# A change to a kernel

A Trainium2 kernel in raw Bass. Each change is traced through the code before it is run; then its result is given, and at the end why.

## The kernel

This version passes the check below. Parts that the changes do not touch are left out, as marked.

~~~python
import math
from contextlib import ExitStack
import concourse.bass as bass
from concourse import mybir
F32 = mybir.dt.float32
BF16 = mybir.dt.bfloat16
F16 = mybir.dt.float16
I32 = mybir.dt.int32
ALU = mybir.AluOpType
ACT = mybir.ActivationFunctionType
AX_X = mybir.AxisListType.X
RMAX = bass.bass_isa.ReduceOp.max
P = 128
TPG = 4
GPC = 4
TPC = TPG * GPC
SPC = 2
TPS = TPC // SPC
SW = 76
TWIN = 11
UT = 11
UPP = 8
DVE_TILES = (5,)
CPP = 5
UW = 104
D3 = 96
RANGES = 3
HR = 33
HB = 14
KR = 5
OHS = P + 2
LR = 15
GB = 14
SLACK = 40
WIDE = 512
D = 32
MUL = 8
HID = 64
WN = 4 * MUL * MUL
DM = 8 * MUL
ALPHA = 0.25
C110 = 1.0 / 3.0 ** 0.5
SI_SCALE = 1.0 / MUL ** 0.5
EPS = 1e-5
def gnn_program(nc, x_d, src_d, dst_d, first_d, efT_d, sh_d, w1_d, b1_d, w2_d, si_d, out_d):
    n_out = out_d.shape[0]
    NPAD = x_d.shape[0]
    NP = NPAD // P
    CHUNKS = src_d.shape[0]
    TILES = CHUNKS * TPC
    GROUPS = CHUNKS * GPC
    WIDES = -(-(n_out + SW) // WIDE)
    SUMW = WIDES * WIDE
    NC = P
    SKIPS = -(-NP * D // WIDE)
    PAIRS = CHUNKS // 2
    PT = CPP * TPC + UPP * UT
    PATTERNS = -(-TILES // PT)
    U = PATTERNS * UPP
    DT = U * UT
    CG = (TILES - DT) // TPC
    LAST = TILES - UPP * UT
    REGULAR = (PATTERNS - 1) * PT
    RW = HR * TWIN
    LW = -(-RANGES * RW // 4) * 4
    RISE = n_out / CHUNKS
    NG = NP // GB
    HBS = NP // HB
    SPLITS = 2
    SC = NP // SPLITS
    SHARES = UT - 1
    HPC = GPC // 2
# ... lines 73 to 75 left out
    def dve_evicts(i):
        return len(DVE_TILES) * (i // UT) + sum(t < i % UT for t in DVE_TILES)
    def act_evicts(i):
        return i - dve_evicts(i)
    def chunk_tile(n):
        return n // CPP * PT + n % CPP * TPC
    def unit_tile(u):
        return (u // UPP * PT + CPP * TPC if u < U - UPP else LAST) + u % UPP * UT
    SRC_LOADS = sum(1 + (unit_tile(n * UPP) % TPC != 0) + ((unit_tile(n * UPP) + UPP * UT) % TPC != 0)
                    for n in range(PATTERNS))
    def chunk_turn(n):
        return U * (n + 1) // CG
    def chunks_of(u):
        return [n for n in range(CG) if chunk_turn(n) == u]
    def last_chunk_of(g):
        return CHUNKS - 1 if g == NG - 1 else min(CHUNKS - 1, math.ceil((GB * P * (g + 1) + SLACK) / RISE) - 1)
    def turn_of(g):
        tiles = TPC * (last_chunk_of(g) + 1)
        unit = max(u for u in range(U) if unit_tile(u) < tiles)
        chunk = max(n for n in range(CG) if chunk_tile(n) < tiles)
        return max(unit + 2, chunk_turn(chunk) + 1)
    groups_at = {turn_of(g): g for g in range(NG)}
    assert len(groups_at) == NG
    def tile_of(slot):
        return slot // 2 + slot % 2 * TPS
    def slot_of(tile):
        return tile % TPS * 2 + tile // TPS
    def counted_tiles(row):
        return (row[:, 0:REGULAR].rearrange("p (n q) -> p n q", q=PT)[:, :, CPP * TPC:PT], row[:, LAST:TILES])
    def counted_places(t):
        return t[:, 0:DT - UPP * UT].rearrange("p (n q) -> p n q", q=UPP * UT), t[:, DT - UPP * UT:DT]
    ctx = ExitStack()
    with ctx:
        def sb(name, shape, dt=F32):
            return ctx.enter_context(nc.sbuf_tensor(name, shape, dt))
        def sem(name):
            return ctx.enter_context(nc.semaphore(name))
        y_d = nc.dram_tensor("scaled_x_table", (NPAD, D), F32).ap()
        x1_d = nc.dram_tensor("x1_table", (NPAD, D), F32).ap()
        x_sb = sb("x_sb", [P, NP, D])
        CW = HR * RANGES * P // 2
        room = [sb(f"room{k}", [P, CW]) for k in range(2)]
        z_sb, q_sb = (t[:, 0:NC * D].rearrange("p (c f) -> p c f", f=D) for t in room)
# ... lines 119 to 121 left out
        root = sb("root", [P, NP])
        dinv = sb("dinv", [P, NP])
        mean = sb("mean", [P, NP])
        var = sb("var", [P, NP])
        std = sb("std", [P, NP])
        x1T = [t[:, NC * D + TILES:NC * D + TILES + WIDE] for t in room]
        z_row = sb("z_row", [P, GB, D])
        z_sq = sb("z_sq", [P, GB, D])
# ... lines 130 to 148 left out
        lane_f = sb("lane_f", [P, WIDE])
# ... lines 150 to 166 left out
        sh = [sb(f"sh{k}", [P, TPC, 4]) for k in range(2)]
# ... lines 168 to 173 left out
        def staged(at, shape):
            size = 1
            for d in shape:
                size *= d
            names = "abc"[:len(shape)]
            return stage[:, at:at + size].rearrange(f"p ({' '.join(names)}) -> p {' '.join(names)}",
                                                    **dict(zip(names, shape)))
# ... lines 181 to 188 left out
        near_lanes = sb("near_lanes", [P, LW], F16)
# ... lines 190 to 213 left out
        blocks = q_sb[:, 0:NP, :]
# ... lines 215 to 222 left out
        ps = ctx.enter_context(nc.psum_tensor("ps", [P, 8, 512], F32))
        ps_w = [ps[:, 2 * b:2 * b + 2, :].rearrange("p a (t n) -> p (a t) n", t=2) for b in range(2)]
        ps_h2 = ps[:, 4, :]
        ps_bank = [[ps[:, 2 * b + m, :] for m in range(2)] for b in range(2)]
        ps_pair = ps[:, 6, 0:SPC * SW].rearrange("p (s w) -> p s w", s=SPC)
        ps_xt, ps_si = ps[:, 4, :], ps[:, 0, :]
        ps_mlane = [ps[:, 5 + 2 * b, 0:SW] for b in range(2)]
        ps_sh = [ps[:, 5 + 2 * b, 128:128 + 4 * TPC].rearrange("p (t m) -> p t m", m=4) for b in range(2)]
        ps_sum = [ps[0:m, 7 - l, 0:SPC * SW].rearrange("p (s w) -> p s w", s=SPC) for l, m in enumerate((D, DM))]
        ps_rows = [ps[:, 7 - l, 0:GB * D] for l in range(2)]
        ps_wide = [ps[0:m, 7 - l, :] for l, m in enumerate((D, DM))]
        ps_ring = [ps[:, RANGES * b:RANGES * (b + 1), 0:RW] for b in range(2)]
        ps_dense = ps[:, 6, 0:D3]
        ps_unit = ps[0:D3, 7, 0:UW]
        ps_pos = ps[:, 7, P:P + U]
        ps_low = ps[:, 7, 0:P]
# ... lines 239 to 278 left out
        s_mlane = sem("s_mlane")
        s_shp = sem("s_shp")
# ... lines 281 to 289 left out
        s_dacc = sem("s_dacc")
# ... lines 291 to 297 left out
        s_edge = [sem(f"s_edge{k}") for k in range(2)]
# ... lines 299 to 301 left out
        s_acc = [sem(f"s_acc{l}") for l in range(2)]
# ... lines 303 to 306 left out
        s_tr = [sem(f"s_tr{l}") for l in range(2)]
        s_ld = [sem(f"s_ld{l}") for l in range(2)]
        s_node = [sem(f"s_node{l}") for l in range(2)]
        s_last = [sem(f"s_last{l}") for l in range(2)]
        s_var = [sem(f"s_var{l}") for l in range(2)]
# ... lines 312 to 323 left out
        s_ft = sem("s_ft")
        s_prod = sem("s_prod")
        s_red = sem("s_red")
        s_msg = sem("s_msg")
        s_out = sem("s_out")
        def blocks_of(t, g):
            return t[:, g * GB:(g + 1) * GB, :]
        x_flat = x_sb[:].rearrange("p h f -> p (h f)")
        def skip_pieces(q):
            return [(c, min(P, NP * D - c)) for c in range(q * WIDE, min(NP * D, (q + 1) * WIDE), P)]
        block = ctx.enter_context(nc.Block())
        rows_at = {last_chunk_of(g) + 3: g for g in range(NG - 1)}
# ... lines 336 to 390 left out
            def load_edges(n):
                k = n % 2
                if n >= 2:
                    sp.wait_ge(s_msg, 2 * (n - 1))
                sp.dma_start(efT[k][:], efT_d[n]).then_inc(s_edge[k], 16)
                sp.dma_start(sh[k][:], sh_d[n]).then_inc(s_edge[k], 16)
# ... lines 397 to 442 left out
            def place(made, cols, base, pattern):
                pool.wait_ge(s_pool_c, made)
                pool.affine_select(out=places[:, cols], in_=places[:, cols], compare_op=ALU.not_equal, fill=1.0, base=base,
                                   pattern=pattern, channel_multiplier=1).then_inc(s_pool_c, 1)
# ... lines 447 to 493 left out
        def _(act):
            def clear_sums(layer):
                act.activation(sumT[layer], zero_b[0:sumT[layer].shape[0], 0:1].to_broadcast([sumT[layer].shape[0], SUMW]),
                               ACT.Copy).then_inc(s_zero, 1)
# ... lines 498 to 514 left out
            def middle_part():
                act.wait_ge(s_rest, 1)
                act.activation(table[:, :, D:2 * D], blocks, ACT.Copy).then_inc(s_mid_part, 1)
            def evict(u, t):
                i = u * UT + t
                act.wait_ge(s_count, i + 1)
                if t == 0 and u == 1:
                    act.wait_ge(s_low_part, 1)
                elif t == 0 and u >= 2:
                    act.wait_ge(s_evict, act_evicts(UT * (u - 1)))
                    act.wait_ge(s_apply, u - 1)
                act.activation(counts[u % 2][:, :, t * TWIN:(t + 1) * TWIN].rearrange("p (r h) w -> p r h w", r=RANGES),
                               ps_ring[i % 2].rearrange("p r (h w) -> p r h w", w=TWIN),
                               ACT.Copy).then_inc(s_evict, 1)
            def take_rows(u):
                act.wait_ge(s_apply, u + 1)
                if u >= 1:
                    act.wait_ge(s_placed, u)
                    act.wait_ge(s_dsb, u)
                act.activation(rows_u[:], ps_dense, ACT.Copy).then_inc(s_dsb, 1)
            def deviations(layer, g):
                cut = slice(g * GB, (g + 1) * GB)
                act.wait_ge(s_var[layer], g + 1)
                act.activation(std[:, cut], var[:, cut], ACT.Sqrt, bias=eps[:], scale=1.0 / D).then_inc(s_std[layer], 1)
            def all_deviations(layer):
                act.wait_ge(s_last[layer], 1)
                act.wait_ge(s_std[layer], NG - 1)
                act.activation(std[:], var[:], ACT.Sqrt, bias=eps[:], scale=1.0 / D).then_inc(s_std[layer], 1)
# ... lines 543 to 553 left out
            all_deviations(0)
            act.wait_ge(s_tr[0], NG)
            clear_sums(1)
            for q in range(SKIPS):
                parts_of = skip_pieces(q)
                act.wait_ge(s_xt, q + 1)
                act.activation(x1T[q % 2][0:parts_of[-1][1], 0:P * len(parts_of)], ps_xt[0:parts_of[-1][1], 0:P * len(parts_of)],
                               ACT.Copy).then_inc(s_xtc, 1)
                act.wait_ge(s_si, q + 1)
                if q == 0:
                    act.wait_ge(s_table[1], 16 * NG)
                a, b = parts_of[0][0], sum(parts_of[-1])
                act.activation(x_flat[:, a:b], ps_si[:, 0:b - a], ACT.Copy).then_inc(s_sic, 1)
            def rectify(q):
                act.wait_ge(s_h, q + 1)
                if q >= 2:
                    act.wait_ge(s_w, 2 * (q - 1))
                act.activation(hT[q % 2][:], ps_h2, ACT.Relu, bias=b1[:]).then_inc(s_relu, 1)
            def scalars(n):
                k = n % 2
                act.wait_ge(s_g[1][k], 16 * TPC * (n // 2 + 1))
                if n >= 2:
                    act.wait_ge(s_prod, 2 * GPC * (n - 1))
                act.activation(feat[k][:, :, 0::2, :], xg[k][:, :, 0:MUL].unsqueeze(2).to_broadcast([P, TPC, 2, MUL]),
                               ACT.Copy).then_inc(s_scal, 1)
                act.activation(vec[k][:].rearrange("p t m i -> p t i m"),
                               xg[k][:, :, MUL:D].rearrange("p t (i m) -> p t i m", m=3), ACT.Copy).then_inc(s_scal, 1)
            def harmonics(n):
                k = n % 2
                act.wait_ge(s_edge[k], 32 * (n // 2) + 32)
                if n >= 2:
                    act.wait_ge(s_msg, 2 * (n - 1))
                act.activation(ps_sh[k].rearrange("p (t q) m -> p t q m", q=SPC),
                               sh[k][:].rearrange("p (q t) m -> p t q m", q=SPC), ACT.Copy).then_inc(s_shp, 1)
            act.wait_ge(s_win, 128)
            act.wait_ge(s_w2x, 11)
            act.wait_ge(s_b2, 9)
            act.wait_ge(s_mlane, 2)
            harmonics(0)
            late = {n + 1: g for n, g in rows_at.items()}
            for n in range(CHUNKS):
                rectify(HPC * n)
                scalars(n)
                if n + 1 < CHUNKS:
                    harmonics(n + 1)
                rectify(HPC * n + 1)
                if n in late:
                    deviations(1, late[n])
            all_deviations(1)
        @block.tensor
        def _(pe):
# ... lines 605 to 609 left out
            for n in range(CHUNKS):
# ... lines 611 to 615 left out
                if n % 4 == 3:
                    mm.then_inc(s_tmm, 1)
            pe.wait_ge(s_near, 1)
            all_near = pe.value_load(near[0:1, 0:1], min_val=0, max_val=1)
# ... lines 620 to 639 left out
            def wait_sums_bank():
                if chunks_in[0]:
                    pe.wait_ge(s_acc[0], SPC * chunks_in[0])
                if units_in[0]:
                    pe.wait_ge(s_dacc, units_in[0])
                if groups_out[0]:
                    pe.wait_ge(s_ld[0], groups_out[0])
            def window_sums(n):
                k = n % 2
                pe.wait_ge(s_g[0][k], 16 * TPC * (n // 2 + 1))
                pe.wait_ge(s_oh[0], n + 1)
                wait_sums_bank()
                chunks_in[0] += 1
                for t in range(TPC):
                    mm = pe.matmul(ps_sum[0][:, t // TPS, :], xg[k][:, t, :], oh[0][k][:, t, :],
                                   start=(t % TPS == 0), stop=(t % TPS == TPS - 1))
                mm.then_inc(s_sum[0], 1)
            def message_sums(n, tiles=range(TPS)):
                k = n % 2
                if tiles[0] == 0:
                    pe.wait_ge(s_msg, 2 * n + 2)
                    pe.wait_ge(s_oh[1], n + 1)
                    if n >= 1:
                        pe.wait_ge(s_acc[1], SPC * n)
                for t in tiles:
                    mm = pe.matmul(ps_pair, msg[k][:, SPC * t:SPC * (t + 1), :].rearrange("p s f -> p (s f)"), oh[1][k][:, t::TPS, :],
                                   start=(t == 0), stop=(t == TPS - 1))
                if tiles[-1] == TPS - 1:
                    mm.then_inc(s_sum[1], 1)
            def wide_sums(layer, rows, n, landed):
                HALVES = TPC // 2
                with pe.Fori(0, WIDES) as v:
                    if layer == 0:
                        pe.wait_ge(*landed)
                    else:
                        pe.wait_ge(s_msg, 2 * n + 2)
                    for m in range(HALVES):
                        pe.wait_ge(s_woh[layer], n * (WIDES * HALVES) + v * HALVES + m + 1)
                        for t in range(2):
                            row = 2 * m + t if layer == 0 else slot_of(2 * m + t)
                            mm = pe.matmul(ps_wide[layer], rows[:, row, :], wide_oh[layer][:, t, :],
                                           start=(m == 0 and t == 0), stop=(m == HALVES - 1 and t == 1))
                        mm.then_inc(s_wmm[layer], 1)
                pe.wait_ge(s_wmm[layer], (n + 1) * (WIDES * HALVES) + 1)
                pe.sem_inc(s_sum[layer], 1)
            def sums_to_rows(layer, g, gathered, dense):
                pe.wait_ge(s_acc[layer], SPC * gathered)
                if layer == 0:
                    pe.wait_ge(s_dacc, dense)
                    groups_out[0] += 1
                if g >= 1:
                    pe.wait_ge(s_ld[layer], g)
                for b in range(GB):
                    col = (g * GB + b) * P
                    mm = pe.matmul(ps_rows[layer][:, b * D:(b + 1) * D], sumT[layer][:, col:col + P],
                                   parts[0:D3, :] if layer == 0 else places[:], start=True, stop=True)
                mm.then_inc(s_tr[layer], 1)
            def count_tile(i):
                pe.wait_ge(s_spread, i + 1)
                if i >= 2:
                    if (i - 2) % UT in DVE_TILES:
                        pe.wait_ge(s_evict_d, dve_evicts(i - 1))
                    else:
                        pe.wait_ge(s_evict, act_evicts(i - 1))
                for r in range(RANGES):
                    mm = pe.matmul(ps_ring[i % 2][:, r, :], ohlow[:, i % LR, 0:P], spread[i % KR][:, r * RW:(r + 1) * RW],
                                   start=True, stop=True)
                mm.then_inc(s_count, 1)
            def apply_counts(u, share):
                if share == 0:
# ... lines 710 to 719 left out
                if share == SHARES - 1:
                    mm.then_inc(s_apply, 1)
            def place_unit(u):
                pe.wait_ge(s_dsb, u + 1)
                pe.wait_ge(s_place, u + 1)
                wait_sums_bank()
                units_in[0] += 1
                pe.matmul(ps_unit, rows_u[:], place_u[:], start=True, stop=True).then_inc(s_placed, 1)
# ... lines 728 to 740 left out
            def pick_rows(tile):
                pe.wait_ge(s_ohs, tile * 2 + 3)
                pe.matmul(ps_low, ohlow[:, 0, 0:P], ident_b[:], start=True, stop=True).then_inc(s_turned, 1)
                pe.wait_ge(s_turnedc, tile + 1)
                for j in range(HBS):
                    if j >= 4:
                        pe.wait_ge(s_pick, tile * (2 * HBS) + 2 * (j - 4) + 1)
                    for v in range(3):
                        mm = pe.matmul(ps_piece[j], ohlowT, table[:, j * HB:(j + 1) * HB, v * D:(v + 1) * D],
                                       start=(v == 0), stop=(v == 2))
                    mm.then_inc(s_piece, 1)
# ... lines 752 to 784 left out
            for q in range(SKIPS):
# ... lines 786 to 793 left out
                for b, (c, w) in enumerate(skip_pieces(q)):
                    mm = pe.matmul(ps_si[:, b * P:b * P + w], x1T[q % 2][0:w, b * P:(b + 1) * P], si[0:w, 0:w],
                                   start=True, stop=True)
                mm.then_inc(s_si, 1)
            pe.wait_ge(s_sic, SKIPS)
            def hidden_pair(n, k, m, edges, first):
                if m == 0:
                    pe.wait_ge(s_edge[k], edges)
                if not first:
                    pe.wait_ge(s_relu, HPC * n + m)
                pe.matmul(ps_h2, w1[:, 2 * m:2 * m + 2, :].rearrange("p g h -> p (g h)"), efT[k][:],
                          start=True, stop=True).then_inc(s_h, 1)
            def weights(n, j, first=False):
                if not first:
                    pe.wait_ge(s_prod, 2 * (GPC * n + j - 1))
                for v in range(2):
                    pe.matmul(ps_bank[j % 2][v], ones_b[:],
                              b2p[:].rearrange("p h f -> p (h f)"), start=True, stop=False)
                pe.wait_ge(s_relu, HPC * n + j // 2 + 1)
                for v in range(2):
                    t = j % 2 * 2 + v
                    mm = pe.matmul(ps_bank[j % 2][v], hT[j // 2][:, t * P:(t + 1) * P],
                                   w2t[:].rearrange("p h c o i -> p (h c o i)"), start=False, stop=True)
                mm.then_inc(s_w, 1)
            def message_rows(n):
                return msg[n % 2]
            def chunk(n, k, edges, at, sums, done=None, pieces=1):
                hidden_pair(n, k, 0, edges, at == 0)
                weights(n, 0, at == 0)
                weights(n, 1, at == 0)
                hidden_pair(n, k, 1, edges, False)
                if done is not None:
                    sums_to_rows(1, done, n - 1, 0)
                elif at and pieces == 2:
                    sums(n - 1, range(0, TPS // 2))
                weights(n, 2)
                weights(n, 3)
                if done is not None:
                    pe.wait_ge(s_ld[1], done + 1)
                    sums(n - 1)
                elif at and pieces == 2:
                    sums(n - 1, range(TPS // 2, TPS))
                elif at:
                    sums(n - 1)
            with pe.If(all_near == 1):
                for n in range(CHUNKS):
                    chunk(n, n % 2, 32 * (n // 2) + 32, n,
                          message_sums, rows_at.get(n), 2)
                message_sums(CHUNKS - 1)
                sums_to_rows(1, NG - 1, CHUNKS, 0)
            with pe.Else():
                for k in range(2):
                    chunk(k, k, 32, k, lambda m: wide_sums(1, message_rows(m), m, None))
                with pe.Fori(1, PAIRS) as i:
# ... lines 848 to 853 left out
        def _(dve):
            steps = [0]
            def step(ins):
                steps[0] += 1
                ins.then_inc(s_dve_c, 1)
                dve.wait_ge(s_dve_c, steps[0])
# ... lines 860 to 862 left out
            dve.tensor_tensor(rel_b[:].rearrange("p (m t) -> p m t", t=TPS), dst_i[:].rearrange("p (m t) -> p m t", t=TPS),
                              first_of.to_broadcast([P, CHUNKS * SPC, TPS]), ALU.subtract).then_inc(s_rel, 1)
            dve.wait_ge(s_pool_c, 1)
            step(dve.tensor_copy(lane_f[:], lane_i[:]))
            step(dve.tensor_copy(lane[:], lane_f[:, 0:NC].unsqueeze(2).to_broadcast([P, NC, TPC])))
            dve.wait_ge(s_rel, 2)
            def tile_one_hots(i):
                if i >= 4:
                    dve.wait_ge(s_tmm, i - 3)
                dve.tensor_tensor(oht[:, i % 4],
                                  rel_tile[:, 4 * TPC * i:4 * TPC * (i + 1)].rearrange("p (n t) -> p n t", t=TPC).unsqueeze(
                                      2).to_broadcast([P, 4, TWIN, TPC]),
                                  lane[:, 0:TWIN, :].unsqueeze(1).to_broadcast([P, 4, TWIN, TPC]),
                                  ALU.is_equal).then_inc(s_toh, 1)
# ... lines 877 to 917 left out
            def halves(t, k):
                return t[:, 2048 * k:2048 * (k + 1)].rearrange("p (c t) -> p c t", t=TPC)
            def degree_one_hots(i, k, n):
                cols = slice(n * TPC, n * TPC + TPC) if isinstance(n, int) else bass.ds(n * TPC, TPC)
                for v, m, oht in ((hi, NP, ohhi), (lo, NC, ohlo)):
                    dve.tensor_tensor(halves(oht, k)[:, 0:m, :], v[:, cols].unsqueeze(1).to_broadcast([P, m, TPC]),
                                      lane[:, 0:m, :], ALU.is_equal).then_inc(s_doh, 1)
# ... lines 925 to 1024 left out
            def tiles(t, first, count):
                if isinstance(first, int):
                    return t[:, first:first + count]
                return t[:, bass.ds(first, count)]
            def one_hots(layer, n):
                k = n % 2
                if n >= 2:
                    dve.wait_ge(s_sum[layer], n - 1)
                a = chunk_tile(n) if layer == 0 else n * TPC
                spans_of = near_lanes[:, 0:SW] if layer == 0 else ps_mlane[k]
                if layer == 1:
                    dve.wait_ge(s_shp, n + 1)
                dve.tensor_tensor(oh[layer][k], rel_b[:, a:a + TPC].unsqueeze(2).to_broadcast([P, TPC, SW]),
                                  spans_of.unsqueeze(1).to_broadcast([P, TPC, SW]),
                                  ALU.is_equal).then_inc(s_oh[layer], 1)
            def load_bases(tile):
                at = tile // TPG
                _, found = nc.values_load_multi_w_load_instructions(
                    first_i[0:1, at:at + GPC], engines=[mybir.EngineType.DVE], min_val=0, max_val=n_out,
                    skip_runtime_bounds_check_because="the first edges of spans point to nodes 0 to n_out, the padding's")
                return found[::GPC // SPC]
            def add_sums(n, bases):
                dve.wait_ge(s_sum[1], n + 1)
                if n:
                    dve.wait_ge(s_acc[1], SPC * n)
                for v in range(SPC):
                    at = bass.ds(bases[v], SW)
                    part = slice(v * DM, (v + 1) * DM)
                    dve.tensor_tensor(sumT_all[part, at], sumT_all[part, at], ps_pair[part, v, :],
                                      ALU.add).then_inc(s_acc[1], 1)
            def add_wide_sums(layer, n, reduced=None, of=None):
                HALVES = TPC // 2
                dsts, first = (dst_f, n * TPC) if of is None else of
                chain = (1 + 2 * WIDES) * n
                if layer == 1:
                    dve.wait_ge(s_red, reduced)
                dve.wait_ge(s_wadd[layer], chain)
                dve.tensor_copy(wide_lane, lane_f[:]).then_inc(s_wadd[layer], 1)
                with dve.Fori(0, WIDES) as v:
                    dve.wait_ge(s_wadd[layer], chain + 2 * v + 1)
                    for m in range(HALVES):
                        made = n * (WIDES * HALVES) + v * HALVES + m
                        dve.wait_ge(s_wmm[layer], made + 1)
                        dve.tensor_tensor(wide_oh[layer], tiles(dsts, first + 2 * m, 2).unsqueeze(2).to_broadcast([P, 2, WIDE]),
                                          wide_lane.unsqueeze(1).to_broadcast([P, 2, WIDE]),
                                          ALU.is_equal).then_inc(s_woh[layer], 1)
                    dve.wait_ge(s_woh[layer], made + 1)
                    dve.tensor_scalar(wide_lane, wide_lane, float(WIDE), None,
                                      ALU.add).then_inc(s_wadd[layer], 1)
                    dve.wait_ge(s_wmm[layer], made + 2)
                    at = bass.ds(v * WIDE, WIDE)
                    dve.tensor_tensor(sumT_all[0:(D, DM)[layer], at], sumT_all[0:(D, DM)[layer], at], ps_wide[layer], ALU.add).then_inc(s_wadd[layer], 1)
                dve.wait_ge(s_wadd[layer], chain + 2 * WIDES + 1)
                dve.sem_inc(s_acc[layer], SPC)
            def link(layer, ins):
                links[layer] += 1
                ins.then_inc(s_node[layer], 1)
                return links[layer]
            links = [0, 0]
            def spread_over(t, g):
                return t[:, g * GB:(g + 1) * GB].unsqueeze(2).to_broadcast([P, GB, D])
            def fetch_rows(layer, g, z):
                dve.wait_ge(s_tr[layer], g + 1)
                rows = ps_rows[layer].rearrange("p (h f) -> p h f", f=D)
                if layer == 0:
                    dve.tensor_tensor(z, rows, spread_over(dinv, g), ALU.mult).then_inc(s_ld[0], 1)
                    dve.wait_ge(s_ld[0], g + 1)
                    dve.wait_ge(s_node[0], link(0, dve.tensor_tensor(z, z, blocks_of(x_sb, g), ALU.add)))
                else:
                    dve.wait_ge(s_sic, SKIPS)
                    dve.tensor_tensor(z, rows, blocks_of(x_sb, g), ALU.add).then_inc(s_ld[1], 1)
            def centre(layer, g, z):
                cols = slice(g * GB, (g + 1) * GB)
                if layer == 1:
                    dve.wait_ge(s_ld[1], g + 1)
                dve.wait_ge(s_node[layer], link(layer, dve.tensor_reduce(mean[:, cols], z, AX_X, ALU.add)))
                dve.wait_ge(s_node[layer], link(layer, dve.scalar_tensor_tensor(
                    out=z, in0=spread_over(mean, g), scalar=-1.0 / D, in1=z, op0=ALU.mult, op1=ALU.add)))
                dve.wait_ge(s_node[layer], link(layer, dve.tensor_tensor(z_sq[:], z, z, ALU.mult)))
                return dve.tensor_reduce(var[:, cols], z_sq[:], AX_X, ALU.add)
            def scale(layer, g, z, made):
                cols = slice(g * GB, (g + 1) * GB)
                dve.wait_ge(s_std[layer], made)
                dve.wait_ge(s_node[layer], link(layer, dve.reciprocal(root[:, cols], std[:, cols])))
                to = x_sb if layer == 0 else q_sb
                dve.tensor_tensor(blocks_of(to, g), z, spread_over(root, g), ALU.mult).then_inc(s_row[layer], 1)
            def normalise(layer, buffer):
                links[layer] = 0
                dve.wait_ge(s_std[layer], NG - 1)
                for g in range(NG):
                    fetch_rows(layer, g, blocks_of(buffer, g))
                    last = centre(layer, g, blocks_of(buffer, g))
                    dve.wait_ge(s_node[layer], link(layer, last))
                dve.sem_inc(s_last[layer], 1)
                for g in range(NG):
                    scale(layer, g, blocks_of(buffer, g), NG)
            def rest_of_high_part():
                dve.wait_ge(s_high_part, 1)
                dve.wait_ge(s_table[0], 16 * SPLITS)
                dve.tensor_tensor(blocks, blocks, table[:, :, 0:D], ALU.subtract).then_inc(s_rest, 1)
            def low_part():
                dve.wait_ge(s_mid_part, 1)
                dve.tensor_tensor(table[:, :, 2 * D:D3], blocks, table[:, :, D:2 * D],
                                  ALU.subtract).then_inc(s_low_part, 1)
            def spread_tile(i):
                if i >= KR:
                    dve.wait_ge(s_count, i - KR + 1)
                dve.tensor_scalar(ohlow[:, i % LR, 0:P + 1], low_lanes[:, :, 0:43], low[:, i:i + 1], None,
                                  ALU.is_equal).then_inc(s_ohlow, 1)
                dve.tensor_scalar(spread[i % KR], near_lanes[:], key[:, i:i + 1], None, ALU.is_equal).then_inc(s_spread, 1)
            def evict(u, t):
                i = u * UT + t
                dve.wait_ge(s_count, i + 1)
                if u >= 2:
                    dve.wait_ge(s_apply, u - 1)
                dve.tensor_copy(counts[u % 2][:, :, t * TWIN:(t + 1) * TWIN].rearrange("p (r h) w -> p r h w", r=RANGES),
                                ps_ring[i % 2].rearrange("p r (h w) -> p r h w", w=TWIN)).then_inc(s_evict_d, 1)
            gathered_adds, dense_adds, bases = [0], [0], []
            def wait_adds():
                if gathered_adds[0]:
                    dve.wait_ge(s_acc[0], gathered_adds[0])
                if dense_adds[0]:
                    dve.wait_ge(s_dacc, dense_adds[0])
            def load_unit_bases(u):
                _, bases = nc.values_load_multi_w_load_instructions(
                    unit_first[0:1, u:u + 4], engines=[mybir.EngineType.DVE], min_val=0, max_val=n_out,
                    skip_runtime_bounds_check_because="the first edges of tiles point to nodes 0 to n_out, the padding's")
                return bases
            def place_of(u):
                if u >= 1:
                    dve.wait_ge(s_placed, u)
                dve.tensor_scalar(place_u[:], lane_f[:, 0:UW], pos[:, u:u + 1], None, ALU.is_equal).then_inc(s_place, 1)
            def add_unit(u):
                if u % 4 == 0:
                    bases[:] = load_unit_bases(u)
                dve.wait_ge(s_placed, u + 1)
                wait_adds()
                at = bass.ds(bases[u % 4], UW)
                dve.tensor_tensor(sumT_all[0:D3, at], sumT_all[0:D3, at], ps_unit, ALU.add).then_inc(s_dacc, 1)
                dense_adds[0] += 1
            def add_gathered(n, bases):
                dve.wait_ge(s_sum[0], n + 1)
                for v in range(SPC):
                    wait_adds()
                    at = bass.ds(bases[v], SW)
                    dve.tensor_tensor(sumT_all[0:D, at], sumT_all[0:D, at], ps_sum[0][:, v, :],
                                      ALU.add).then_inc(s_acc[0], 1)
                    gathered_adds[0] += 1
            def clear_pads(k):
                dve.memset(counts[k][:, :, UT * TWIN:P], 0.0).then_inc(s_pads, 1)
# ... lines 1175 to 1259 left out
                    with dve.Fori(0, TPC) as t:
                        add_picked_rows(m, t)
                    add_wide_sums(0, m + CG, of=(dst_c, m * TPC))
                dve.sem_inc(s_dacc, U)
                normalise(0, z_sb)
            dve.wait_ge(s_zero, 2)
            for b in range(2):
                dve.tensor_copy(ps_mlane[b], lane_f[:, 0:SW]).then_inc(s_mlane, 1)
            dve.wait_ge(s_mlane, 2)
            def features(n, k, landed, first):
                dve.wait_ge(s_g[1][k], landed)
                dve.wait_ge(s_shp, n + 1)
                if not first:
                    dve.wait_ge(s_prod, 2 * GPC * n)
                    dve.wait_ge(s_ft, 2 * n)
                dve.tensor_tensor(dots[:], xg[k][:, :, MUL:D].rearrange("p t (i m) -> p t i m", m=3),
                                  ps_sh[k][:, :, 1:4].unsqueeze(2).to_broadcast([P, TPC, MUL, 3]),
                                  ALU.mult).then_inc(s_ft, 1)
                dve.wait_ge(s_ft, 2 * n + 1)
                dve.tensor_reduce(feat[k][:, :, 1, :], dots[:], AX_X, ALU.add).then_inc(s_ft, 1)
            def products(n, k, j, first):
                g = GPC * n + j
# ... lines 1282 to 1286 left out
                dve.tensor_tensor(
# ... lines 1288 to 1290 left out
                    .to_broadcast([P, TPG, 3, MUL, MUL]),
                    ALU.mult).then_inc(s_prod, 1)
                dve.tensor_tensor(
                    prod[b][:, :, 3:6],
                    ps_w[b][:, :, 3 * MUL * MUL:].rearrange("p t (o i) -> p t o i", o=MUL).unsqueeze(2)
                    .to_broadcast([P, TPG, 3, MUL, MUL]),
                    vec[k][:, cut].unsqueeze(3).to_broadcast([P, TPG, 3, MUL, MUL]),
                    ALU.mult).then_inc(s_prod, 1)
            def reduce_products(n, k, j):
                g = GPC * n + j
                dve.wait_ge(s_prod, 2 * g + 2)
                dve.tensor_reduce(
                    msg[k][:, TPG * j:TPG * (j + 1), 2 * MUL:DM],
                    prod[j % 2].rearrange("p t c o i -> p t (c o) i"),
                    AX_X, ALU.add).then_inc(s_red, 1)
            def messages(n, k):
                dve.wait_ge(s_red, GPC * n + GPC)
                dve.tensor_tensor(msg[k][:, :, 4 * MUL:DM], msg[k][:, :, 4 * MUL:DM],
                                  ps_sh[k][:, :, 0:1].to_broadcast([P, TPC, 4 * MUL]), ALU.mult).then_inc(s_msg, 1)
                dve.tensor_tensor(msg[k][:, :, 0:3 * MUL].rearrange("p t (m o) -> p t m o", m=3),
                                  msg[k][:, :, 2 * MUL:3 * MUL].unsqueeze(2).to_broadcast([P, TPC, 3, MUL]),
                                  ps_sh[k][:, :, 1:4].unsqueeze(3).to_broadcast([P, TPC, 3, MUL]),
                                  ALU.mult).then_inc(s_msg, 1)
            def edge_chunk(n, k, landed, at, near_sums, done=None):
                first = at == 0
                features(n, k, landed, first)
                dve.wait_ge(s_ft, 2 * n + 2)
                dve.wait_ge(s_scal, 2 * n + 2)
                if at >= 2:
                    dve.wait_ge(s_sum[1], n - 1)
                if near_sums and at >= 1:
                    bases = load_bases(TPC * (n - 1))
                for j in range(GPC):
                    products(n, k, j, first and j < 2)
                    if near_sums and j == 0:
                        one_hots(1, n)
                    if j >= 1:
                        reduce_products(n, k, j - 1)
                    if not near_sums and j == 1 and at >= 1:
                        add_wide_sums(1, n - 1, GPC * n + 1)
                    if done is not None and j == 2:
                        fetch_rows(1, done, blocks_of(z_sb, done))
                    if near_sums and j == 3 and at >= 1 and done is None:
                        add_sums(n - 1, bases)
                reduce_products(n, k, GPC - 1)
                messages(n, k)
                if done is not None:
                    add_sums(n - 1, bases)
            with dve.If(all_near == 1):
                for n in range(CHUNKS):
                    edge_chunk(n, n % 2, 16 * TPC * (n // 2 + 1), n, True, rows_at.get(n))
                    if n in rows_at:
                        centre(1, rows_at[n], blocks_of(z_sb, rows_at[n])).then_inc(s_var[1], 1)
                    if n - 2 in rows_at:
                        scale(1, rows_at[n - 2], blocks_of(z_sb, rows_at[n - 2]), rows_at[n - 2] + 1)
                add_sums(CHUNKS - 1, load_bases(TPC * (CHUNKS - 1)))
                fetch_rows(1, NG - 1, blocks_of(z_sb, NG - 1))
                centre(1, NG - 1, blocks_of(z_sb, NG - 1)).then_inc(s_last[1], 1)
                scale(1, NG - 1, blocks_of(z_sb, NG - 1), NG)
            with dve.Else():
                dve.sem_inc(s_var[1], NG - 1)
                for k in range(2):
                    edge_chunk(k, k, 16 * TPC, k, False)
                with dve.Fori(1, PAIRS) as i:
                    for k in range(2):
                        edge_chunk(2 * i + k, k, 16 * TPC * i + 16 * TPC, 2, False)
                add_wide_sums(1, CHUNKS - 1, GPC * CHUNKS)
                normalise(1, z_sb)
def kernel(**inputs):
    import numpy as np
    import concourse.bacc as bacc
    from concourse.bass_utils import run_bass_kernel_spmd
    x, src, dst = (np.asarray(inputs[n]) for n in ("x", "src", "dst"))
    ef, sh = np.asarray(inputs["edge_attr_32"]), np.asarray(inputs["edge_attr_4"])
    w1, b1 = np.asarray(inputs["L1_gnn_W1"]), np.asarray(inputs["L1_gnn_b1"])
    w2, b2 = np.asarray(inputs["L1_gnn_W2"]), np.asarray(inputs["L1_gnn_b2"])
    si0, si1 = np.asarray(inputs["L1_gnn_si_w0"]), np.asarray(inputs["L1_gnn_si_w1"])
    n, e = x.shape[0], src.shape[0]
    chunks = -(-e // (P * TPC))
    chunks += chunks % 2
    ep = chunks * P * TPC
    rows = -(-(n + 1) // P) * P
    def padded(a, count, value=0):
        out = np.full((count, *a.shape[1:]), value, a.dtype)
        out[:a.shape[0]] = a
        return out
    dst_p = padded(dst, ep, n)
    w1_g = np.zeros((P, GPC, HID), w1.dtype)
    for g in range(GPC):
        w1_g[D * g:D * (g + 1), g, :] = w1
    w2_p = np.zeros((P, WN), w2.dtype)
    for to, of in enumerate((0, 1, 3, 2)):
        w2_p[0:HID, 64 * to:64 * to + 64] = w2[:, 64 * of:64 * of + 64]
        w2_p[HID, 64 * to:64 * to + 64] = b2[64 * of:64 * of + 64]
    si_p = np.zeros((P, P), si0.dtype)
    for g in range(P // D):
        si_p[D * g:D * g + MUL, D * g:D * g + MUL] = si0
        for m in range(3):
            si_p[D * g + MUL + m:D * (g + 1):3, D * g + MUL + m:D * (g + 1):3] = si1
    arrays = {
        "x": padded(x, rows),
        "src": np.ascontiguousarray(padded(src, ep).reshape(chunks, TPC, P).transpose(0, 2, 1)),
        "dst": np.ascontiguousarray(dst_p.reshape(chunks * TPC, P).T),
        "first": np.ascontiguousarray(dst_p[::TPG * P].reshape(1, -1)),
        "efT": np.ascontiguousarray(padded(ef, ep).reshape(chunks, GPC, TPG * P, D).transpose(0, 1, 3, 2)
                                    .reshape(chunks, GPC * D, TPG * P)),
        "sh": np.ascontiguousarray(padded(sh, ep).reshape(chunks, TPC, P, 4).transpose(0, 2, 1, 3)),
        "w1": w1_g,
        "b1": np.ascontiguousarray(b1.reshape(-1, 1)),
        "w2": w2_p,
        "si": si_p,
    }
    nc = bacc.Bacc("TRN2", target_bir_lowering=False, num_devices=1)
    args = [nc.dram_tensor(f"in_{name}", a.shape, mybir.dt.from_np(a.dtype), kind="ExternalInput").ap()
            for name, a in arrays.items()]
    out = nc.dram_tensor("out_rows", (n, D), F32, kind="ExternalOutput").ap()
    gnn_program(nc, *args, out)
    r = run_bass_kernel_spmd(nc, [{f"in_{name}": a for name, a in arrays.items()}], core_ids=[0])
    return r.results[0]["out_rows"]
~~~

## The check

Each version is built for the chip and then run in the instruction-level simulator with its race detector on. The run must end, and the outputs must be finite and agree with the reference within bounds. A version can fail by a data race, a semaphore race, a deadlock, NaN or inf, wrong values, a read of memory that it has not written, or a refusal by the build. The simulator fills memory that was never written with NaN and refuses most reads of bytes that still belong to an earlier tile.

## Change 1, to the kernel above

~~~diff
--- before.py
+++ after.py
@@ -226,10 +226,10 @@
         ps_bank = [[ps[:, 2 * b + m, :] for m in range(2)] for b in range(2)]
         ps_pair = ps[:, 6, 0:SPC * SW].rearrange("p (s w) -> p s w", s=SPC)
         ps_xt, ps_si = ps[:, 4, :], ps[:, 0, :]
-        ps_mlane = [ps[:, 5 + 2 * b, 0:SW] for b in range(2)]
-        ps_sh = [ps[:, 5 + 2 * b, 128:128 + 4 * TPC].rearrange("p (t m) -> p t m", m=4) for b in range(2)]
+        ps_mlane = ps[:, 5, 0:SW]
+        ps_sh = [ps[:, 5, 128 + 4 * TPC * b:128 + 4 * TPC * (b + 1)].rearrange("p (t m) -> p t m", m=4) for b in range(2)]
         ps_sum = [ps[0:m, 7 - l, 0:SPC * SW].rearrange("p (s w) -> p s w", s=SPC) for l, m in enumerate((D, DM))]
-        ps_rows = [ps[:, 7 - l, 0:GB * D] for l in range(2)]
+        ps_rows = [ps[:, 7, 0:GB * D]] * 2
         ps_wide = [ps[0:m, 7 - l, :] for l, m in enumerate((D, DM))]
         ps_ring = [ps[:, RANGES * b:RANGES * (b + 1), 0:RW] for b in range(2)]
         ps_dense = ps[:, 6, 0:D3]
@@ -578,24 +578,13 @@
                                ACT.Copy).then_inc(s_scal, 1)
                 act.activation(vec[k][:].rearrange("p t m i -> p t i m"),
                                xg[k][:, :, MUL:D].rearrange("p t (i m) -> p t i m", m=3), ACT.Copy).then_inc(s_scal, 1)
-            def harmonics(n):
-                k = n % 2
-                act.wait_ge(s_edge[k], 32 * (n // 2) + 32)
-                if n >= 2:
-                    act.wait_ge(s_msg, 2 * (n - 1))
-                act.activation(ps_sh[k].rearrange("p (t q) m -> p t q m", q=SPC),
-                               sh[k][:].rearrange("p (q t) m -> p t q m", q=SPC), ACT.Copy).then_inc(s_shp, 1)
             act.wait_ge(s_win, 128)
             act.wait_ge(s_w2x, 11)
             act.wait_ge(s_b2, 9)
-            act.wait_ge(s_mlane, 2)
-            harmonics(0)
-            late = {n + 1: g for n, g in rows_at.items()}
+            late = {n + 3: g for n, g in rows_at.items()}
             for n in range(CHUNKS):
                 rectify(HPC * n)
                 scalars(n)
-                if n + 1 < CHUNKS:
-                    harmonics(n + 1)
                 rectify(HPC * n + 1)
                 if n in late:
                     deviations(1, late[n])
@@ -682,18 +671,20 @@
                         mm.then_inc(s_wmm[layer], 1)
                 pe.wait_ge(s_wmm[layer], (n + 1) * (WIDES * HALVES) + 1)
                 pe.sem_inc(s_sum[layer], 1)
-            def sums_to_rows(layer, g, gathered, dense):
-                pe.wait_ge(s_acc[layer], SPC * gathered)
-                if layer == 0:
-                    pe.wait_ge(s_dacc, dense)
-                    groups_out[0] += 1
-                if g >= 1:
-                    pe.wait_ge(s_ld[layer], g)
-                for b in range(GB):
+            def sums_to_rows(layer, g, gathered, dense, blocks=range(GB)):
+                if blocks[0] == 0:
+                    pe.wait_ge(s_acc[layer], SPC * gathered)
+                    if layer == 0:
+                        pe.wait_ge(s_dacc, dense)
+                        groups_out[0] += 1
+                    if g >= 1:
+                        pe.wait_ge(s_ld[layer], g)
+                for b in blocks:
                     col = (g * GB + b) * P
                     mm = pe.matmul(ps_rows[layer][:, b * D:(b + 1) * D], sumT[layer][:, col:col + P],
                                    parts[0:D3, :] if layer == 0 else places[:], start=True, stop=True)
-                mm.then_inc(s_tr[layer], 1)
+                if blocks[-1] == GB - 1:
+                    mm.then_inc(s_tr[layer], 1)
             def count_tile(i):
                 pe.wait_ge(s_spread, i + 1)
                 if i >= 2:
@@ -817,28 +808,27 @@
                 mm.then_inc(s_w, 1)
             def message_rows(n):
                 return msg[n % 2]
-            def chunk(n, k, edges, at, sums, done=None, pieces=1):
+            def chunk(n, k, edges, at, sums, pieces=1):
                 hidden_pair(n, k, 0, edges, at == 0)
                 weights(n, 0, at == 0)
                 weights(n, 1, at == 0)
                 hidden_pair(n, k, 1, edges, False)
-                if done is not None:
-                    sums_to_rows(1, done, n - 1, 0)
-                elif at and pieces == 2:
+                if at and pieces == 2:
                     sums(n - 1, range(0, TPS // 2))
                 weights(n, 2)
                 weights(n, 3)
-                if done is not None:
-                    pe.wait_ge(s_ld[1], done + 1)
-                    sums(n - 1)
-                elif at and pieces == 2:
+                if at and pieces == 2:
                     sums(n - 1, range(TPS // 2, TPS))
                 elif at:
                     sums(n - 1)
             with pe.If(all_near == 1):
                 for n in range(CHUNKS):
                     chunk(n, n % 2, 32 * (n // 2) + 32, n,
-                          message_sums, rows_at.get(n), 2)
+                          message_sums, 2)
+                    if n in rows_at:
+                        sums_to_rows(1, rows_at[n], n - 1, 0, range(0, GB // 2))
+                    if n - 1 in rows_at:
+                        sums_to_rows(1, rows_at[n - 1], n - 2, 0, range(GB // 2, GB))
                 message_sums(CHUNKS - 1)
                 sums_to_rows(1, NG - 1, CHUNKS, 0)
             with pe.Else():
@@ -1031,9 +1021,7 @@
                 if n >= 2:
                     dve.wait_ge(s_sum[layer], n - 1)
                 a = chunk_tile(n) if layer == 0 else n * TPC
-                spans_of = near_lanes[:, 0:SW] if layer == 0 else ps_mlane[k]
-                if layer == 1:
-                    dve.wait_ge(s_shp, n + 1)
+                spans_of = near_lanes[:, 0:SW] if layer == 0 else ps_mlane
                 dve.tensor_tensor(oh[layer][k], rel_b[:, a:a + TPC].unsqueeze(2).to_broadcast([P, TPC, SW]),
                                   spans_of.unsqueeze(1).to_broadcast([P, TPC, SW]),
                                   ALU.is_equal).then_inc(s_oh[layer], 1)
@@ -1093,21 +1081,36 @@
                 else:
                     dve.wait_ge(s_sic, SKIPS)
                     dve.tensor_tensor(z, rows, blocks_of(x_sb, g), ALU.add).then_inc(s_ld[1], 1)
-            def centre(layer, g, z):
-                cols = slice(g * GB, (g + 1) * GB)
+            def mean_of(layer, g, z):
                 if layer == 1:
                     dve.wait_ge(s_ld[1], g + 1)
-                dve.wait_ge(s_node[layer], link(layer, dve.tensor_reduce(mean[:, cols], z, AX_X, ALU.add)))
-                dve.wait_ge(s_node[layer], link(layer, dve.scalar_tensor_tensor(
-                    out=z, in0=spread_over(mean, g), scalar=-1.0 / D, in1=z, op0=ALU.mult, op1=ALU.add)))
-                dve.wait_ge(s_node[layer], link(layer, dve.tensor_tensor(z_sq[:], z, z, ALU.mult)))
-                return dve.tensor_reduce(var[:, cols], z_sq[:], AX_X, ALU.add)
-            def scale(layer, g, z, made):
+                link(layer, dve.tensor_reduce(mean[:, g * GB:(g + 1) * GB], z, AX_X, ALU.add))
+            def less_mean(layer, g, z):
+                dve.wait_ge(s_node[layer], links[layer])
+                link(layer, dve.scalar_tensor_tensor(
+                    out=z, in0=spread_over(mean, g), scalar=-1.0 / D, in1=z, op0=ALU.mult, op1=ALU.add))
+            def squares(layer, z):
+                dve.wait_ge(s_node[layer], links[layer])
+                link(layer, dve.tensor_tensor(z_sq[:], z, z, ALU.mult))
+            def variance(layer, g):
+                dve.wait_ge(s_node[layer], links[layer])
+                return dve.tensor_reduce(var[:, g * GB:(g + 1) * GB], z_sq[:], AX_X, ALU.add)
+            def centre(layer, g, z):
+                mean_of(layer, g, z)
+                less_mean(layer, g, z)
+                squares(layer, z)
+                return variance(layer, g)
+            def inverse(layer, g, made):
                 cols = slice(g * GB, (g + 1) * GB)
                 dve.wait_ge(s_std[layer], made)
-                dve.wait_ge(s_node[layer], link(layer, dve.reciprocal(root[:, cols], std[:, cols])))
+                link(layer, dve.reciprocal(root[:, cols], std[:, cols]))
+            def scaled(layer, g, z):
+                dve.wait_ge(s_node[layer], links[layer])
                 to = x_sb if layer == 0 else q_sb
                 dve.tensor_tensor(blocks_of(to, g), z, spread_over(root, g), ALU.mult).then_inc(s_row[layer], 1)
+            def scale(layer, g, z, made):
+                inverse(layer, g, made)
+                scaled(layer, g, z)
             def normalise(layer, buffer):
                 links[layer] = 0
                 dve.wait_ge(s_std[layer], NG - 1)
@@ -1263,9 +1266,12 @@
                 dve.sem_inc(s_dacc, U)
                 normalise(0, z_sb)
             dve.wait_ge(s_zero, 2)
-            for b in range(2):
-                dve.tensor_copy(ps_mlane[b], lane_f[:, 0:SW]).then_inc(s_mlane, 1)
-            dve.wait_ge(s_mlane, 2)
+            dve.tensor_copy(ps_mlane, lane_f[:, 0:SW]).then_inc(s_mlane, 1)
+            dve.wait_ge(s_mlane, 1)
+            def harmonics(n, k, edges):
+                dve.wait_ge(s_edge[k], edges)
+                dve.tensor_copy(ps_sh[k].rearrange("p (t q) m -> p t q m", q=SPC),
+                                sh[k][:].rearrange("p (q t) m -> p t q m", q=SPC)).then_inc(s_shp, 1)
             def features(n, k, landed, first):
                 dve.wait_ge(s_g[1][k], landed)
                 dve.wait_ge(s_shp, n + 1)
@@ -1311,8 +1317,9 @@
                                   msg[k][:, :, 2 * MUL:3 * MUL].unsqueeze(2).to_broadcast([P, TPC, 3, MUL]),
                                   ps_sh[k][:, :, 1:4].unsqueeze(3).to_broadcast([P, TPC, 3, MUL]),
                                   ALU.mult).then_inc(s_msg, 1)
-            def edge_chunk(n, k, landed, at, near_sums, done=None):
+            def edge_chunk(n, k, edges, landed, at, near_sums, centred=None, ready=None):
                 first = at == 0
+                harmonics(n, k, edges)
                 features(n, k, landed, first)
                 dve.wait_ge(s_ft, 2 * n + 2)
                 dve.wait_ge(s_scal, 2 * n + 2)
@@ -1328,21 +1335,29 @@
                         reduce_products(n, k, j - 1)
                     if not near_sums and j == 1 and at >= 1:
                         add_wide_sums(1, n - 1, GPC * n + 1)
-                    if done is not None and j == 2:
-                        fetch_rows(1, done, blocks_of(z_sb, done))
-                    if near_sums and j == 3 and at >= 1 and done is None:
+                    if centred is not None:
+                        z = blocks_of(z_sb, centred)
+                        if j == 1:
+                            fetch_rows(1, centred, z)
+                        if j == 2:
+                            mean_of(1, centred, z)
+                        if j == 3:
+                            less_mean(1, centred, z)
+                    if ready is not None and j == 1:
+                        inverse(1, ready, ready + 1)
+                    if ready is not None and j == 2:
+                        scaled(1, ready, blocks_of(z_sb, ready))
+                    if near_sums and j == 3 and at >= 1:
                         add_sums(n - 1, bases)
                 reduce_products(n, k, GPC - 1)
+                if centred is not None:
+                    squares(1, z)
                 messages(n, k)
-                if done is not None:
-                    add_sums(n - 1, bases)
+                if centred is not None:
+                    variance(1, centred).then_inc(s_var[1], 1)
             with dve.If(all_near == 1):
                 for n in range(CHUNKS):
-                    edge_chunk(n, n % 2, 16 * TPC * (n // 2 + 1), n, True, rows_at.get(n))
-                    if n in rows_at:
-                        centre(1, rows_at[n], blocks_of(z_sb, rows_at[n])).then_inc(s_var[1], 1)
-                    if n - 2 in rows_at:
-                        scale(1, rows_at[n - 2], blocks_of(z_sb, rows_at[n - 2]), rows_at[n - 2] + 1)
+                    edge_chunk(n, n % 2, 32 * (n // 2) + 32, 16 * TPC * (n // 2 + 1), n, True, rows_at.get(n - 2), rows_at.get(n - 4))
                 add_sums(CHUNKS - 1, load_bases(TPC * (CHUNKS - 1)))
                 fetch_rows(1, NG - 1, blocks_of(z_sb, NG - 1))
                 centre(1, NG - 1, blocks_of(z_sb, NG - 1)).then_inc(s_last[1], 1)
@@ -1350,10 +1365,10 @@
             with dve.Else():
                 dve.sem_inc(s_var[1], NG - 1)
                 for k in range(2):
-                    edge_chunk(k, k, 16 * TPC, k, False)
+                    edge_chunk(k, k, 32, 16 * TPC, k, False)
                 with dve.Fori(1, PAIRS) as i:
                     for k in range(2):
-                        edge_chunk(2 * i + k, k, 16 * TPC * i + 16 * TPC, 2, False)
+                        edge_chunk(2 * i + k, k, 32 * i + 32, 16 * TPC * i + 16 * TPC, 2, False)
                 add_wide_sums(1, CHUNKS - 1, GPC * CHUNKS)
                 normalise(1, z_sb)
 def kernel(**inputs):
~~~

### Trace

**Step 1. The hunks.**
- PSUM views: `ps_mlane` becomes one view in bank 5, columns 0 to 75. Both `ps_sh` go to bank 5, columns 128 to 191 and 192 to 255. `ps_rows` is bank 7 for both layers (layer 1 was bank 6).
- ACT: `harmonics` and its waits on `s_edge`, `s_msg` and `s_mlane` go. `late` moves from key+1 to key+3.
- PE: `sums_to_rows` takes `blocks`. `chunk` loses `done`. Blocks 0 to 6 run after chunk key, blocks 7 to 13 after chunk key+1.
- DVE `one_hots`: reads the single `ps_mlane` and drops its `s_shp` wait.
- DVE norm helpers: `centre` and `scale` are split, with waits on `links[layer]`.
- DVE: one `s_mlane` increment; `harmonics` is now a `tensor_copy` on DVE.
- `edge_chunk`: gains `edges`, `centred` (key+2) and `ready` (key+4).

**Step 2. Is bank 5 free of two engines?** In layer 1, `ps_w` uses banks 0 to 3, `ps_h2` bank 4, `ps_pair` bank 6 and rows bank 7. Every printed layer-1 user of bank 5 (`ps_mlane`, `ps_sh`) is DVE. An older user is `ps_ring[1]`, banks 3 to 5, read by ACT and DVE evictions and written by PE. DVE writes bank 5 only after `dve.wait_ge(s_zero, 2)`. That second increment is `clear_sums(1)` on ACT, behind the evictions and behind `act.wait_ge(s_tr[0], NG)`. The PSUM page of the Trainium skill calls the ScalarE queue strict FIFO, and PE's matmuls complete in program order, so ACT's and PE's uses of `ps_ring[1]` are finished.

**Step 3. Operand legality.** `harmonics` copies fp32 SBUF to fp32 PSUM on VectorE, which the PSUM page allows. `one_hots` has one PSUM input (`ps_mlane`) with `rel_b`; `features` and `messages` each have one, `ps_sh`. No instruction gained a second PSUM tensor. The column ranges 0–75, 128–191 and 192–255 are disjoint and within 512.

**Step 4. Order around `ps_sh` and `sh`.** Write to read: `features` waits `s_shp` at n+1, and DVE makes one increment per chunk. For n=0 it is 1, for n=50 it is 51. Could `harmonics(n)` overwrite `ps_sh[k]` while `messages(n-2)` reads it? It waits `s_edge[k]` at `32 * (n // 2) + 32`, and `load_edges(n)` starts only after `sp.wait_ge(s_msg, 2 * (n - 1))`, which is the completion of both instructions of `messages(n-2)`. For n=2: s_msg 2, s_edge 64. The same chain protects `sh[k]` from the reload, since `features(n-2)` already waited for the copy. In the `Else` loop, chunk 2i+k gets `32 * i + 32`, the same number.

**Step 5. What hung on the removed ACT waits?** `s_mlane` at 2 told ACT that DVE had left layer 0. Now `rectify(0)` needs `s_h`, which PE gives after `s_sic` SKIPS, and ACT itself waits `s_table[1]` at `16 * NG` at q=0, which needs all the layer-0 table rows. `scalars` waits the layer-1 gather, and for n≥2 `s_prod` at `2 * GPC * (n - 1)`, covering the readers of `feat[k]` and `vec[k]`. `rectify` keeps its `s_w` wait for `hT`. None of these leans on the old `s_msg` wait.

**Step 6. `ps_mlane` without `s_shp`.** The copy is followed by `dve.wait_ge(s_mlane, 1)`, on the same engine and before any chunk. It is never rewritten.

**Step 7. Rows in bank 7.** The older layer-0 readers of bank 7 are DVE, before layer 1. PE's first layer-1 rows wait `s_acc[1]` at `SPC * (n - 1)`, far later on DVE. Both halves write disjoint columns with `start=True, stop=True` per block, so clearing bits loses no partial sum. DVE reads at edge chunk key+2, j=1, after `s_tr` g+1, which only the half ending at block 13 increments. The next group's first half waits `s_ld[1]` at g, and the second half follows it on PE.

**Step 8. Are `sumT` columns still being added to?** At key = last+3, `gathered` is key−1, so chunks 0 to last+1 have been added. The second half runs beside `add_sums(key)` at most, whose bases lie beyond the group boundary by the `SLACK` rule that sets `last_chunk_of`. No overlap shows.

**Step 9. Deadlock over key+1 and key+2.** DVE in chunk key+2 waits for PE's tail of chunk key+1. That tail needs `s_prod` of chunk key+1, `s_msg` of chunk key and older `s_acc`, all before on DVE. ACT's `deviations` after chunk key+3 needs `s_var` g+1, issued at the end of DVE chunk key+2. DVE chunk key+4, j=1 waits `s_std` g+1; ACT's chunk key+3 needs nothing from DVE chunk key+4. `add_sums(n-1)` at j=3 waits `s_sum[1]` n, given by PE after `weights(n, 3)`, which needs only `products(n, 2)`. No cycle.

**Step 10. Does key+4 stay inside CHUNKS?** The sizes are not printed. `RANGES * HR` = 99 and GB = 14 suggest NP = 98, NG = 7; the tile patterns fit CHUNKS = 100, with RISE near 125. Then `last_chunk_of(5)` = ceil(10792/125) − 1 = 86, key 89, centred 91, deviations 92, ready 93. All run, and earlier groups are about 14 chunks apart, so `centred` and `ready` never meet in one chunk.

**Step 11. Split norm chain.** j=1 fetch; j=2 `mean_of` waits `s_ld`; j=3 `less_mean` waits the link; then `squares`, then `variance`, each waiting `links[layer]`. `z_sq` is rewritten for the next group only after DVE waited `s_std`, which follows `s_var`. The final `centre` comes after `ready` of group NG−2. `all_deviations(1)` rewrites `std` after `s_last`, when the earlier reciprocals were already waited for in `scaled`. In `normalise`, `links` is reset and each wait has the value the old code used.

**Step 12. Unseen lines.** Where the output stores wait `s_row[1]` is left out. `scaled` now comes at chunk key+4 rather than after key+2, so a store placed ahead of `load_edges(key+4)` on SP would block; nothing printed shows that.

**Step 13. Weighing.** No printed line yields a fault. The riskiest new access is DVE's write of `ps_sh[k]`, closed by `sp.wait_ge(s_msg, 2 * (n - 1))` through `s_edge`. The remaining doubt is the placement of the stores, which would be a hang. A pass is forecast.

Verdict before the run: it passes the check (chance of passing: 83 in 100).

### Result

The version passed the check. It also gave the right result on a Trainium2 chip.

## Why change 1 passed

A near version failed with a data race:

~~~text
PsumBankConflict: PSUM bank conflict (core 0): Activation WRITE(ps) and the earlier DVE READ(ps) both use PSUM bank 5, partitions 0-31, and nothing orders them: the earlier instruction is DVE instruction #2333 and engine Activation is only synchronized with DVE instructions through #2332.
Prior Instruction I-31867 : DVE TensorTensor wait:S[s_shp]>=1 out=[dt.float32@stage_set+1536:[[4704, 128], [1, 384]]] in=[dt.float32@xg0_set+8:[[512, 128], [32, 16], [1, 24]], dt.float32@ps_set+2689:[[4096, 128], [4, 16], [0, 8], [1, 3]]] op=AluOpType.mult  update:S[s_ft]++1
[cut]
~~~

From that version to this one (the hunks that bear on the fault; 3 others are left out):

~~~diff
--- before.py
+++ after.py
@@ -579,22 +579,11 @@
                 act.activation(vec[k][:].rearrange("p t m i -> p t i m"),
                                xg[k][:, :, MUL:D].rearrange("p t (i m) -> p t i m", m=3), ACT.Copy).then_inc(s_scal, 1)
-            def harmonics(n):
-                k = n % 2
-                act.wait_ge(s_edge[k], 32 * (n // 2) + 32)
-                if n >= 2:
-                    act.wait_ge(s_msg, 2 * (n - 1))
-                act.activation(ps_sh[k].rearrange("p (t q) m -> p t q m", q=SPC),
-                               sh[k][:].rearrange("p (q t) m -> p t q m", q=SPC), ACT.Copy).then_inc(s_shp, 1)
             act.wait_ge(s_win, 128)
             act.wait_ge(s_w2x, 11)
             act.wait_ge(s_b2, 9)
-            act.wait_ge(s_mlane, 1)
-            harmonics(0)
             late = {n + 3: g for n, g in rows_at.items()}
             for n in range(CHUNKS):
                 rectify(HPC * n)
                 scalars(n)
-                if n + 1 < CHUNKS:
-                    harmonics(n + 1)
                 rectify(HPC * n + 1)
                 if n in late:
@@ -1282,4 +1269,8 @@
             dve.tensor_copy(ps_mlane, lane_f[:, 0:SW]).then_inc(s_mlane, 1)
             dve.wait_ge(s_mlane, 1)
+            def harmonics(n, k, edges):
+                dve.wait_ge(s_edge[k], edges)
+                dve.tensor_copy(ps_sh[k].rearrange("p (t q) m -> p t q m", q=SPC),
+                                sh[k][:].rearrange("p (q t) m -> p t q m", q=SPC)).then_inc(s_shp, 1)
             def features(n, k, landed, first):
                 dve.wait_ge(s_g[1][k], landed)
@@ -1327,6 +1318,7 @@
                                   ps_sh[k][:, :, 1:4].unsqueeze(3).to_broadcast([P, TPC, 3, MUL]),
                                   ALU.mult).then_inc(s_msg, 1)
-            def edge_chunk(n, k, landed, at, near_sums, centred=None, ready=None):
+            def edge_chunk(n, k, edges, landed, at, near_sums, centred=None, ready=None):
                 first = at == 0
+                harmonics(n, k, edges)
                 features(n, k, landed, first)
                 dve.wait_ge(s_ft, 2 * n + 2)
~~~

The easiest place to break was bank 5. This change puts `ps_mlane` and both `ps_sh` views there, so nothing separates one chunk's harmonics from the next by bank any more. It holds because `harmonics` is now `dve.tensor_copy(ps_sh[k]...`: every printed layer-1 access to bank 5 comes from DVE. The reuse of `ps_sh[k]` is closed by `sp.wait_ge(s_msg, 2 * (n - 1))` through `s_edge[k]`.

The near version kept that copy on ACT. Its message names an Activation write and DVE instruction #2333, a read at `ps_set+2689`. That is 2560 + 128 + 1, the `features` read of `ps_sh[0]`, with `wait:S[s_shp]>=1`, so chunk 0. The write is likely `harmonics(1)`, which had no `s_msg` wait below n = 2 and goes to columns 192 to 255. The columns differ but the bank is shared.

The rule comes from the message: two engines on one PSUM bank and partitions need an order. The PSUM page agrees, at other columns too, and calls it a hardware error.

The kernel before the change kept `ps_sh` and `ps_mlane` in banks 5 and 7 by parity, so ACT filled one bank while DVE read the other. Its `s_msg` and `s_shp` waits ordered reuse of each.

The trace in hindsight. The forecast was right. Step 2 decided it: it asked whether bank 5 has two engines in layer 1 and found only DVE. Step 4 closed the reuse of `ps_sh[k]`.

Step 9 is false in "which needs only `products(n, 2)`". `weights(n, 3)` waits `s_prod` at 2 * (4n + 2), which is the products through `products(n, 1)`, and it also waits `s_relu`. The absence of a cycle still follows.

Step 10's NP, NG and CHUNKS are guesses. Step 7's "older layer-0 readers of bank 7 are DVE" rests partly on left-out lines, since the reader of `ps_low` is not printed.

The pass settles step 12's doubt for the inputs run: the stores do not block. Whether the `Else` path was exercised is not shown.

To carry over. When PSUM views that alternated between banks are merged into one bank, list every engine that touches that bank, at any columns, and check that any two of them are ordered or that only one engine remains.
